# A change to a kernel

A Trainium2 kernel in Tile for eight cores. Each change is traced through the code before it is run; then its result is given, and at the end why.

## The inputs

From the reference program:

~~~python
kernel_name = 'mk_adaln_d1_jaxref_r4_fd6cbe'
~~~

The reference program's inputs, by name, type and shape, before any split over the cores:

~~~text
L0_attn_x: bfloat16 [2, 2048, 256]
L0_attn_Wq: bfloat16 [256, 256]
L0_attn_bq: bfloat16 [256]
L0_attn_Wk: bfloat16 [256, 256]
L0_attn_bk: bfloat16 [256]
L0_attn_Wv: bfloat16 [256, 256]
L0_attn_bv: bfloat16 [256]
L0_attn_Wo: bfloat16 [256, 256]
L0_attn_bo: bfloat16 [256]
L0_ffn_w_g: bfloat16 [256, 8]
L0_ffn_c_fc: bfloat16 [8, 256, 1024]
L0_ffn_c_proj: bfloat16 [8, 1024, 256]
L0_c: bfloat16 [2, 256]
L0_wmod: bfloat16 [256, 1536]
~~~

## The kernel

This version passes the check below.

~~~python
import numpy as np
import concourse.bass as bass
import concourse.tile as tile
from concourse import mybir
ACT = mybir.ActivationFunctionType
ALU = mybir.AluOpType
F32 = mybir.dt.float32
F16 = mybir.dt.float16
BF16 = mybir.dt.bfloat16
I32 = mybir.dt.int32
I16 = mybir.dt.int16
U32 = mybir.dt.uint32
GROUPS = [list(range(8))]
NQ = 512
CAP = 1280
NC16 = 784 + 256 + 256 + 2
KV = 2048 + 4 * 272
SC = float(np.sqrt(0.25 * 128.0 / np.log(2.0)))
EXPS = float(np.log(2.0) / 128.0)
DVE_EVERY = 5
LAG = 4
LAGV = 8
NWARM = 18
def input_shard_spec():
    return {
        "L0_attn_x": ("core_a", ("core_b", "hbm"), None),
        "L0_c": ("core_a", None),
    }
def _consts():
    pos = np.arange(2048, dtype=np.float32)
    inv = (1.0 / 10000.0 ** (np.arange(8, dtype=np.float32) / np.float32(8))).astype(np.float32)
    ang = pos[None, :] * inv[:, None]
    sin, cos = np.sin(ang).astype(np.float32) * SC, np.cos(ang).astype(np.float32) * SC
    tab = np.zeros((4, 128, 2, 512), np.float16)
    c16 = np.tile(cos, (16, 1))
    s16 = np.tile(sin, (16, 1))
    for q in range(4):
        tab[q, :, 0] = c16[:, 512 * q : 512 * q + 512]
        tab[q, :, 1] = s16[:, 512 * q : 512 * q + 512]
    c = np.zeros((128, NC16), np.float16)
    c[:, 0:128] = np.eye(128)
    c[:, 128:256] = np.triu(np.ones((128, 128)))
    for par in range(2):
        for h in range(4):
            for d in range(16):
                c[64 * par + 16 * h + d, 256 + 128 * par + 32 * h + d] = 1.0
                c[64 * par + 16 * h + d, 784 + 128 * par + 32 * h + (d + 8) % 16] = 1.0 if d < 8 else -1.0
            c[4 * par + h, 512 + 128 * par + 32 * h + 16] = 1.0
    for p in range(128):
        c[p, 768 + p // 16] = 1.0
    c[:, 776:784] = np.arange(8)
    c[:, 1040:1296] = np.arange(1, 257)
    c[:, 1296] = np.arange(1, 129)
    c[:, 1297] = np.arange(129, 257)
    f = np.zeros((128, 2), np.float32)
    f[16::32, 0] = -8.0
    f[:, 1] = 1e-5
    before = np.zeros((8, 128, 8), np.float32)
    for r in range(8):
        before[r, :, :r] = 1.0
    return tab, c, f, before
def kernel(tc: tile.TileContext, ins: dict, outs: list) -> None:
    nc = tc.nc
    x_d = ins["L0_attn_x"]
    out_d = outs[0]
    tab_np, c16_np, cf_np, bef_np = _consts()
    tab_d = nc.inline_tensor(tab_np, name="ropetab")
    c16_d = nc.inline_tensor(c16_np, name="consts16")
    cf_d = nc.inline_tensor(cf_np, name="constsf")
    bef_d = nc.inline_tensor(bef_np, name="before")
    pid = nc.sync.partition_id()
    with (
        tc.sbuf_pool(name="const", bufs=1) as cp,
        tc.sbuf_pool(name="work", bufs=2) as wp,
        tc.sbuf_pool(name="pt", bufs=10) as ptp,
        tc.sbuf_pool(name="ep", bufs=1) as ep,
        tc.psum_pool(name="sps", bufs=3) as sps,
        tc.psum_pool(name="acc", bufs=2) as accp,
    ):
        def ps_tile(name):
            return sps.tile([128, 1024], F32, name=name, tag="s")
        def ac_tile(name, dt=F32):
            return accp.tile([128, 512] if dt == F32 else [128, 1024], dt, name=name, tag="acc")
        x_sb = cp.tile([128, 4, 256], BF16, name="x_sb")
        nc.sync.dma_start(x_sb[:], x_d.rearrange("a (i p) d -> p (a i) d", p=128))
        rows = cp.tile([1, 5, 256], BF16, name="rows")
        nc.scalar.dma_start(rows[:, 0, :], ins["L0_c"][:, :])
        wmod = cp.tile([128, 2, 1536], BF16, name="wmod", tag="wmod")
        wmod_v = ins["L0_wmod"].rearrange("(k p) n -> p k n", p=128)
        nc.scalar.dma_start(wmod[:, :, 0:512], wmod_v[:, :, 0:512])
        c16 = cp.tile([128, NC16], F16, name="c16")
        nc.scalar.dma_start(c16[:], c16_d[:, :])
        ident = c16[:, 0:128]
        tri = c16[:, 128:256]
        sel = [c16[:, 256:384], c16[:, 384:512]]
        selr = [c16[:, 784:912], c16[:, 912:1040]]
        selm = [c16[0:8, 512:640], c16[0:8, 640:768]]
        hmask = c16[:, 768:776]
        iota8 = c16[:, 776:784]
        iota = c16[:, 1040:1296]
        tokid = c16[:, 1296:1298]
        W = {n: cp.tile([128, 2, 256], BF16, name="w" + n) for n in "kqvo"}
        def wload(eng, n):
            eng.dma_start(W[n][:], ins["L0_attn_W" + n].rearrange("(k p) n -> p k n", p=128))
        wload(nc.sync, "k")
        for i, n in ((0, "k"), (1, "q"), (2, "v"), (3, "o")):
            nc.gpsimd.dma_start(rows[:, 1 + i, :], ins["L0_attn_b" + n][:].unsqueeze(0))
        tabs = cp.tile([128, 2, NQ], F16, name="tabs", tag="tabs")
        nc.sync.dma_start(tabs[:], tab_d[bass.ds(pid % 4, 1), :, :, :].rearrange("a p t n -> p (a t) n"))
        wload(nc.sync, "q")
        cf = cp.tile([128, 2], F32, name="cf")
        nc.gpsimd.dma_start(cf[:], cf_d[:, :])
        wload(nc.sync, "v")
        nc.gpsimd.dma_start(wmod[:, :, 512:1536], wmod_v[:, :, 512:1536])
        wload(nc.gpsimd, "o")
        bef = cp.tile([128, 8], F32, name="bef")
        nc.sync.dma_start(bef[:], bef_d[bass.ds(pid, 1), :, :].rearrange("a p e -> p (a e)"))
        wg = cp.tile([128, 2, 8], BF16, name="wg")
        nc.gpsimd.dma_start(wg[:], ins["L0_ffn_w_g"].rearrange("(k p) e -> p k e", p=128))
        kb = cf[:, 0:1]
        one1 = cp.tile([1, 1], BF16, name="one1")
        nc.vector.memset(one1[:], 1.0)
        ones = cp.tile([128, 128], F16, name="ones")
        nc.vector.memset(ones[:], 1.0)
        ones1 = cp.tile([1, 128], BF16, name="ones1")
        nc.vector.memset(ones1[:], 1.0)
        warm = cp.tile([128, 512], F16, name="warm", tag="warm")
        nc.vector.memset(warm[:], 0.0)
        wps0 = sps.tile([128, 1024], F32, name="wps0", tag="s")
        def warm_up(n):
            for _ in range(n):
                nc.tensor.matmul(wps0[:, 0:512], warm[:, 0:128], warm[:], start=True, stop=True)
        warm_up(NWARM)
        epst = cp.tile([128, 2], F32, name="epst")
        nc.vector.memset(epst[:], 1e-5)
        epsb = epst[:, 0:1]
        nc.scalar.activation(epst[:, 1:2], epsb, ACT.Sqrt)
        mine = cp.tile([128, KV], F16, name="mine")
        mine_k = mine[:, 0:2048].rearrange("p (g n) -> p g n", g=4)
        mine_v = mine[:, 2048:KV].rearrange("p (k h c) -> p k h c", k=4, h=16)
        nc.gpsimd.memset(mine[:, 2048:KV], 1.0)
        every = cp.tile([128, 8, KV], F16, name="every", tag="xch")
        kvall = cp.tile([128, 3, KV], F16, name="kvall", tag="kh")
        qS = cp.tile([128, 4, 512], F16, name="qS", tag="qS")
        cps = ac_tile("cps")
        for g in range(2):
            nc.tensor.matmul(cps[:, g : g + 1], rows[:, 0, 128 * g : 128 * g + 128], one1[:], start=True, stop=True)
        ccol = cp.tile([128, 2], F32, name="ccol")
        nc.vector.tensor_copy(ccol[:], cps[:, 0:2])
        th = cp.tile([128, 2], F32, name="th")
        nc.scalar.activation(th[:], ccol[:], ACT.Tanh, scale=0.5)
        hc = cp.tile([128, 2], F32, name="hc")
        nc.vector.tensor_scalar(hc[:], th[:], 0.5, 0.5, op0=ALU.mult, op1=ALU.add)
        silu = cp.tile([128, 2], F16, name="silu")
        nc.vector.tensor_tensor(silu[:], hc[:], ccol[:], op=ALU.mult)
        mps = ac_tile("mps")
        def modcol(dst, chunk):
            for g in range(2):
                for k in range(2):
                    nc.tensor.matmul(
                        dst[:, g : g + 1],
                        wmod[:, k, 256 * chunk + 128 * g : 256 * chunk + 128 * g + 128],
                        silu[:, k : k + 1],
                        start=k == 0, stop=k == 1,
                    )
        modcol(mps[:, 0:2], 0)
        modcol(mps[:, 2:4], 1)
        mcol = cp.tile([128, 4], F32, name="mcol")
        nc.vector.tensor_copy(mcol[:, 0:2], mps[:, 0:2])
        nc.vector.tensor_scalar(mcol[:, 2:4], mps[:, 2:4], 1.0, None, op0=ALU.add)
        bps = ac_tile("bps")
        for r in range(3):
            for g in range(2):
                nc.tensor.matmul(bps[:, 2 * r + g : 2 * r + g + 1], rows[:, 1 + r, 128 * g : 128 * g + 128], one1[:], start=True, stop=True)
        bcol = cp.tile([128, 6], F32, name="bcol")
        nc.vector.tensor_copy(bcol[:], bps[:, 0:6])
        def run(gen):
            for _ in gen:
                pass
        def rsqrt(dst, var, n, nm):
            v = cp.tile([128, n], F32, name="rv" + nm)
            a = cp.tile([128, n], F32, name="ra" + nm)
            hi = cp.tile([128, n], I32, name="rh" + nm)
            y = cp.tile([128, n], I32, name="ry" + nm)
            u = cp.tile([128, n], F32, name="ru" + nm)
            nc.vector.tensor_scalar(v[:], var, 1e-5, None, op0=ALU.add)
            nc.vector.tensor_scalar(hi[:], v[:].bitcast(I32), 1, None, op0=ALU.arith_shift_right)
            nc.vector.tensor_scalar(a[:], v[:], -0.5, None, op0=ALU.mult)
            nc.vector.tensor_scalar(y[:], hi[:], -1.0, float(0x5F3759DF), op0=ALU.mult, op1=ALU.add)
            cur = y[:].bitcast(F32)
            for it in range(2):
                nc.vector.tensor_tensor(u[:], cur, cur, op=ALU.mult)
                nc.vector.tensor_tensor(u[:], u[:], a[:], op=ALU.mult)
                nxt = dst if it == 1 else cur
                nc.vector.scalar_tensor_tensor(nxt, u[:], 1.5, cur, op0=ALU.add, op1=ALU.mult)
        def layernorm_T(src_f, n, hT, sh, sc, nm, newton):
            mv = cp.tile([128, n, 2], F32, name="mv" + nm)
            for i in range(n):
                st = wp.tile([128, 6], F32, name="st")
                nc.vector.bn_stats(st[:], src_f(i))
                nc.vector.bn_aggr(mv[:, i, :], st[:])
            rs = cp.tile([128, n], F32, name="rs" + nm)
            if newton:
                rsqrt(rs[:], mv[:, :, 1], n, nm)
            else:
                sd = cp.tile([128, n], F32, name="sd" + nm)
                nc.scalar.activation(sd[:], mv[:, :, 1], ACT.Sqrt, bias=epsb)
                nc.vector.reciprocal(rs[:], sd[:])
            xn = (ptp if n == 4 else wp).tile([128, n, 256], F16, name="xn" + nm, tag="pt" if n == 4 else "xn")
            if n == 2:
                xnt[int(nm[1])] = xn
            for i in range(n):
                nc.vector.tensor_scalar(xn[:, i, :], src_f(i), mv[:, i, 0:1], rs[:, i : i + 1], op0=ALU.subtract, op1=ALU.mult)
            yield
            tp = ac_tile("tp" + nm, F16)
            tpv = tp[:, 0 : 256 * n].rearrange("p (g n) -> p g n", g=2)
            for i in range(n):
                for g in range(2):
                    nc.tensor.transpose(tpv[:, g, 128 * i : 128 * i + 128], xn[:, i, 128 * g : 128 * g + 128], ident)
            nc.vector.tensor_scalar(hT[:, 0, :], tpv[:, 0, :], sc[:, 0:1], sh[:, 0:1], op0=ALU.mult, op1=ALU.add)
            nc.scalar.activation(hT[:, 1, :], tpv[:, 1, :], ACT.Identity, bias=sh[:, 1:2], scale=sc[:, 1:2])
        hT = cp.tile([128, 2, 512], F16, name="hT", tag="hT")
        run(layernorm_T(lambda i: x_sb[:, i, :], 4, hT, mcol[:, 0:2], mcol[:, 2:4], "1", False))
        warm_up(8)
        def project(n, G, ps):
            for k in range(2):
                nc.tensor.matmul(ps, W[n][:, k, 128 * G : 128 * G + 128], hT[:, k, :], start=k == 0, stop=k == 1)
        def rope_spread(ps, ev, sp, extra):
            tt = ptp.tile([128, 2, 512], F16, name="tt", tag="pt")
            for a in range(2):
                nc.vector.tensor_tensor(tt[:, a, :], ev[:], tabs[:, a, :], op=ALU.mult)
            for par in range(2):
                o = sp[:, 512 * par : 512 * par + 512]
                nc.tensor.matmul(o, sel[par], tt[:, 0, :], start=True, stop=False)
                nc.tensor.matmul(o, selr[par], tt[:, 1, :], start=False, stop=extra is None)
                if extra is not None:
                    nc.tensor.matmul(o, selm[par], extra, start=False, stop=True)
        ksum = cp.tile([128, 2], F32, name="ksum")
        km = cp.tile([128, 2, 8], F16, name="km")
        kqev = cp.tile([128, 4, 512], F16, name="kqev", tag="kq")
        kev, qev = kqev[:, 0:2, :], kqev[:, 2:4, :]
        kps = ps_tile("kps")
        for G in range(2):
            project("k", G, kps[:, 512 * G : 512 * G + 512])
        qps = ps_tile("qps")
        for G in range(2):
            project("q", G, qps[:, 512 * G : 512 * G + 512])
        def do_k(G):
            nc.scalar.activation(kev[:, G, :], kps[:, 512 * G : 512 * G + 512], ACT.Identity, bias=bcol[:, G : G + 1])
            junk = wp.tile([128, 128], F16, name="junk")
            nc.scalar.activation(junk[:], kev[:, G, 0:512:4], ACT.Abs, accum_out=ksum[:, G : G + 1])
            nc.vector.tensor_scalar(km[:, G, :], hmask, ksum[:, G : G + 1], 1.0 / 128.0, op0=ALU.mult, op1=ALU.mult)
            sp = ps_tile("ksp")
            rope_spread(None, kev[:, G, :], sp, None)
            nc.scalar.activation(mine[:, 1024 * G : 1024 * G + 1024], sp[:], ACT.Identity, bias=kb)
        def do_q(G):
            nc.scalar.activation(qev[:, G, :], qps[:, 512 * G : 512 * G + 512], ACT.Identity, bias=bcol[:, 2 + G : 3 + G])
            aq = wp.tile([128, 512], F16, name="aq", tag="jk")
            nc.vector.tensor_scalar(aq[:].bitcast(I16), qev[:, G, :].bitcast(I16), 0x7FFF, None, op0=ALU.bitwise_and)
            mp = ac_tile("mp")
            nc.tensor.matmul(mp[0:8, :], km[:, G, :], aq[:], start=True, stop=True)
            mrow = wp.tile([8, 512], F16, name="mrow")
            nc.vector.tensor_scalar(mrow[:], mp[0:8, :], 1.42 * SC * SC / 8.0, None, op0=ALU.mult)
            sp = ps_tile("qsp")
            rope_spread(None, qev[:, G, :], sp, mrow[:])
            nc.vector.tensor_copy(qS[:, 2 * G : 2 * G + 2, :].rearrange("p a n -> p (a n)"), sp[:])
        do_k(0)
        do_q(0)
        do_k(1)
        vps = ps_tile("vps")
        for t in range(4):
            for k in range(2):
                nc.tensor.matmul(vps[:, 256 * t : 256 * t + 256], hT[:, k, 128 * t : 128 * t + 128], W["v"][:, k, :], start=k == 0, stop=k == 1)
        nc.scalar.copy(mine_v[:, :, :, 0:16], vps[:].rearrange("p (k h c) -> p k h c", k=4, h=16))
        with tc.collective(replica_groups=GROUPS, shared_outs=[every[:]], sems=1) as cc:
            (recv,) = cc.sems
            inc = cc.remote_dma_broadcast_einops(every[:], mine[:], remote_sem=recv, repeat="R p f -> S p R f")
            cc.wait_inc(recv, inc, acquire=[every[:]])
        do_q(1)
        base = (pid // 4) * 4
        for j in range(1, 4):
            slot = base + ((pid + j) % 4)
            last_copy = nc.sync.dma_start(kvall[:, j - 1, :], every[:, bass.ds(slot, 1), :].rearrange("p a f -> p (a f)"))
        wall = cp.tile([128, 2, 8, 2048], BF16, name="wall", tag="xch")
        wfc = wall[:, 0, :, :].rearrange("p e (k n) -> p e k n", k=2)
        wpj = wall[:, 1, :, :].rearrange("p e (k n) -> p e k n", k=8)
        for e in range(8):
            for eng_t, src in ((wfc, ins["L0_ffn_c_fc"]), (wpj, ins["L0_ffn_c_proj"])):
                w = nc.sync.dma_start(eng_t[:, e, :, :], src[e, :, :].rearrange("(k p) n -> p k n", p=128))
                tc.add_manual_dep(w.ins, last_copy.ins.name, mybir.DependencyInfo(mybir.DependencyClass.Sync, mybir.DependencyReason.DATA), reason="weights behind exchange")
        mcol2 = cp.tile([128, 4], F32, name="mcol2")
        gate = cp.tile([128, 2, 256], F32, name="gate")
        xb = cp.tile([128, 4, 256], F32, name="xb", tag="xy")
        wog = cp.tile([128, 2, 256], F16, name="wog")
        silb = cp.tile([128, 2, 128], F16, name="silb")
        bvc = cp.tile([128, 2, 128], F16, name="bvc")
        for k in range(2):
            nc.gpsimd.tensor_scalar(silb[:, k, :], ones[:], silu[:, k : k + 1], None, op0=ALU.mult)
            nc.gpsimd.tensor_scalar(bvc[:, k, :], ones[:], bcol[:, 4 + k : 5 + k], None, op0=ALU.mult)
        def late_setup():
            mps2 = ac_tile("mps2")
            modcol(mps2[:, 0:2], 3)
            modcol(mps2[:, 2:4], 4)
            nc.vector.tensor_copy(mcol2[:, 0:2], mps2[:, 0:2])
            nc.vector.tensor_scalar(mcol2[:, 2:4], mps2[:, 2:4], 1.0, None, op0=ALU.add)
            yield
            gcp = cp.tile([128, 512], F32, name="gcp", tag="hT")
            gsg = cp.tile([128, 512], F32, name="gsg", tag="gsg")
            gps = ac_tile("gps")
            for a, ch in enumerate((2, 5)):
                for k in range(2):
                    nc.tensor.matmul(gps[:, 256 * a : 256 * a + 256], silb[:, k, :], wmod[:, k, 256 * ch : 256 * ch + 256], start=k == 0, stop=k == 1)
            nc.vector.tensor_copy(gcp[:], gps[:])
            yield
            obp = ac_tile("obp")
            for k in range(2):
                nc.tensor.matmul(obp[:, 0:256], bvc[:, k, :], W["o"][:, k, :], start=k == 0, stop=False)
            nc.tensor.matmul(obp[:, 0:256], ones1[:], rows[:, 4, :], start=False, stop=True)
            obg = cp.tile([128, 256], F32, name="obg")
            nc.vector.tensor_copy(obg[:], obp[:, 0:256])
            nc.gpsimd.tensor_scalar(gsg[:], gcp[:], 0.0, 2.0, op0=ALU.is_ge, op1=ALU.mult)
            nc.gpsimd.tensor_scalar(gsg[:], gsg[:], -1.0, None, op0=ALU.add)
            nc.gpsimd.tensor_tensor(gcp[:], gcp[:], gsg[:], op=ALU.mult)
            nc.gpsimd.tensor_scalar(gcp[:], gcp[:], 0.25, None, op0=ALU.max)
            nc.gpsimd.tensor_tensor(gate[:].rearrange("p a n -> p (a n)"), gcp[:], gsg[:], op=ALU.mult)
            nc.gpsimd.tensor_tensor(obg[:], obg[:], gate[:, 0, :], op=ALU.mult)
            for i in range(4):
                nc.gpsimd.tensor_tensor(xb[:, i, :], x_sb[:, i, :], obg[:], op=ALU.add)
            for k in range(2):
                nc.gpsimd.tensor_tensor(wog[:, k, :], W["o"][:, k, :], gate[:, 0, :], op=ALU.mult)
        ctx = cp.tile([128, 4, 256], F16, name="ctx")
        lden = cp.tile([128, 4, 4, 4], F32, name="lden")
        part = cp.tile([128, 2, 4, 136], F32, name="part", tag="part")
        unit = [0]
        def ktile(j):
            return mine_k if j == 0 else kvall[:, j - 1, 0:2048].rearrange("p (g n) -> p g n", g=4)
        def vtile(j):
            v = mine[:, 2048:KV] if j == 0 else kvall[:, j - 1, 2048:KV]
            return v.rearrange("p (k h c) -> p k h c", k=4, h=16)
        def exp_vector(pt, s):
            i0 = ep.tile([128, 2, 512], I16, name="i0")
            m0 = ep.tile([128, 2, 512], I16, name="m0")
            z0 = ep.tile([128, 2, 512], F16, name="z0")
            z1 = ep.tile([128, 2, 512], F16, name="z1")
            for a in range(2):
                nc.vector.tensor_scalar(i0[:, a, :], s[:, 512 * a : 512 * a + 512], 16256.0, 0.0, op0=ALU.add, op1=ALU.max)
            for a in range(2):
                nc.vector.tensor_scalar(m0[:, a, :], i0[:, a, :], 127, None, op0=ALU.bitwise_and)
            for a in range(2):
                nc.vector.tensor_scalar(z0[:, a, :], m0[:, a, :], -128.0, 0.00269, op0=ALU.add, op1=ALU.mult)
            for a in range(2):
                nc.vector.tensor_tensor(z1[:, a, :], z0[:, a, :], m0[:, a, :], op=ALU.mult)
            for a in range(2):
                nc.vector.tensor_tensor(pt[:, 512 * a : 512 * a + 512].bitcast(I16), z1[:, a, :], i0[:, a, :], op=ALU.add)
        class Group:
            def __init__(self, hf, g, n, done):
                self.hf, self.g, self.left, self.done, self.acc = hf, g, n, done, None
        def attention(hf, js, done, vec_at, hooks=()):
            pend = []
            last = [None, None]
            def pv(item):
                gr, j, t, hp, pt, _ = item
                start = gr.acc is None
                if start:
                    gr.acc = accp.tile([128, 2, 4, 17], F32, name="acc", tag="acc")
                vv = vtile(j)
                for h2 in range(2):
                    for t2 in range(2):
                        for qt in range(2):
                            nc.tensor.matmul(
                                gr.acc[:, qt, 2 * hp + h2, :],
                                pt[:, h2, t2, 128 * qt : 128 * qt + 128],
                                vv[:, t + t2, 4 * gr.g + 2 * hp + h2, :],
                                start=start, stop=True, skip_group_check=True,
                            )
                            start = False
                gr.left -= 1
                if gr.left == 0:
                    gr.done(gr.hf, gr.g, gr.acc)
            now = 0
            for g in range(4):
                kts = [(j, t) for j in js for t in (0, 2)]
                gr = Group(hf, g, 2 * len(kts), done)
                for j, t in kts:
                    kk = ktile(j)
                    for hp in range(2):
                        s = ps_tile("sc")
                        for t2 in range(2):
                            for h2 in range(2):
                                h = 2 * hp + h2
                                last[0] = nc.tensor.matmul(
                                    s[:, 512 * h2 + 256 * t2 : 512 * h2 + 256 * t2 + 256],
                                    kk[32 * h : 32 * h + 17, g, 128 * (t + t2) : 128 * (t + t2) + 128],
                                    qS[32 * h : 32 * h + 17, g, 256 * hf : 256 * hf + 256],
                                    start=True, stop=True,
                                )
                        pt = ptp.tile([128, 2, 2, 256], BF16, name="pt", tag="pt")
                        ptf = pt[:].rearrange("p a t n -> p (a t n)")
                        vec = now in vec_at
                        if vec:
                            exp_vector(ptf, s)
                        else:
                            last[1] = nc.scalar.activation(ptf, s[:], ACT.Exp, scale=EXPS)
                        pend.append((gr, j, t, hp, pt, now + (LAGV if vec else LAG)))
                        now += 1
                        if now in hooks:
                            next(hooks[now], None)
                    for it in [x for x in pend if x[5] <= now]:
                        pend.remove(it)
                        pv(it)
            for it in pend:
                pv(it)
            return last
        def finish(hf, g, acc, addp):
            tot = wp.tile([128, 2, 4, 17], F32, name="tot")
            tf, af = tot[:].rearrange("p a b c -> p (a b c)"), acc[:].rearrange("p a b c -> p (a b c)")
            if addp:
                nc.vector.tensor_tensor(tf, af, part[:, hf, g, :], op=ALU.add)
            else:
                nc.vector.tensor_copy(tf, af)
            ld = lden[:, 2 * hf : 2 * hf + 2, g, :]
            nc.vector.tensor_copy(ld, tot[:, :, :, 16])
            rl = wp.tile([128, 2, 4], F32, name="rl")
            nc.vector.reciprocal(rl[:], ld)
            nc.vector.tensor_tensor(
                ctx[:, 2 * hf : 2 * hf + 2, 64 * g : 64 * g + 64].rearrange("p q (h c) -> p q h c", h=4),
                tot[:, :, :, 0:16],
                rl[:].unsqueeze(3).to_broadcast([128, 2, 4, 16]),
                op=ALU.mult,
            )
        def save(hf, g, acc):
            nc.vector.tensor_copy(part[:, hf, g, :], acc[:].rearrange("p a b c -> p (a b c)"))
        x2 = cp.tile([128, 4, 256], F32, name="x2")
        h2T = cp.tile([128, 2, 512], F16, name="h2T")
        top = cp.tile([128, 4, 8], F32, name="top")
        topi = cp.tile([128, 4, 8], U32, name="topi")
        oh = cp.tile([128, 4, 2, 8], F16, name="oh")
        pr = cp.tile([128, 4, 2], F32, name="pr")
        rank = cp.tile([128, 4, 2, 8], F32, name="rank")
        rlm = cp.tile([128, 4, 8], F32, name="rlm")
        lcnt = cp.tile([128, 2, 8], F32, name="lcnt")
        xnt = {}
        OH, h2g, ys = [None, None], [None, None], [None, None]
        def gather(hf, shift):
            if OH[hf] is None:
                OH[hf] = cp.tile([128, 2, 8, 128], F16, name=f"OH{hf}", tag=("wmod", "part")[hf])
                h2g[hf] = cp.tile([128, 2, 1024], F16, name=f"h2g{hf}", tag=("h2g0", "xy")[hf])
            r = rlm[:, 2 * hf : 2 * hf + 2, :]
            if shift:
                r2 = wp.tile([128, 2, 8], F32, name="r2")
                nc.vector.tensor_scalar(r2[:], r, -float(shift), None, op0=ALU.add)
                r = r2[:]
            for e in range(8):
                nc.gpsimd.tensor_scalar(OH[hf][:, 1, e, :], iota[:, 0:128], r[:, 1, e : e + 1], None, op0=ALU.is_equal)
            for e in (0, 4):
                nc.vector.tensor_tensor(
                    OH[hf][:, 0, e : e + 4, :], iota[:, 0:128].unsqueeze(1).to_broadcast([128, 4, 128]),
                    r[:, 0, e : e + 4].unsqueeze(2).to_broadcast([128, 4, 128]), op=ALU.is_equal,
                )
            for d in range(2):
                yield
                ps = ps_tile("gp")
                for q4 in range(2):
                    for i in range(2):
                        nc.tensor.matmul(
                            ps[:, 512 * q4 : 512 * q4 + 512], xnt[hf][:, i, 128 * d : 128 * d + 128],
                            OH[hf][:, i, 4 * q4 : 4 * q4 + 4, :].rearrange("p e s -> p (e s)"), start=i == 0, stop=i == 1,
                        )
                if d == 0:
                    nc.vector.tensor_scalar(h2g[hf][:, d, :], ps[:], mcol2[:, 2 + d : 3 + d], mcol2[:, d : d + 1], op0=ALU.mult, op1=ALU.add)
                else:
                    nc.scalar.activation(h2g[hf][:, d, :], ps[:], ACT.Identity, bias=mcol2[:, d : d + 1], scale=mcol2[:, 2 + d : 3 + d])
        def pair(hf, e0, behind=None):
            if ys[hf] is None:
                ys[hf] = cp.tile([128, 8, 256], F16, name=f"y{hf}", tag=("kq", "qS")[hf])
            hids = []
            for e in (e0, e0 + 1):
                ps = ps_tile("f1")
                for m in range(8):
                    for k in range(2):
                        mm = nc.tensor.matmul(ps[:, 128 * m : 128 * m + 128], wfc[:, e, k, 128 * m : 128 * m + 128], h2g[hf][:, k, 128 * e : 128 * e + 128], start=k == 0, stop=k == 1)
                        if behind is not None:
                            follow(mm, behind[0])
                hid = ptp.tile([128, 8, 128], F16, name="hid", tag="pt")
                ge = nc.scalar.activation(hid[:].rearrange("p a n -> p (a n)"), ps[:], ACT.Gelu)
                if behind is not None:
                    follow(ge, behind[1])
                hids.append(hid)
            f2 = ac_tile("f2")
            for a, e in enumerate((e0, e0 + 1)):
                for m in range(8):
                    nc.tensor.matmul(f2[:, 256 * a : 256 * a + 256], hids[a][:, m, :], wpj[:, e, m, :], start=m == 0, stop=m == 7)
            nc.vector.tensor_tensor(
                ys[hf][:, e0 : e0 + 2, :], f2[:].rearrange("p (a n) -> p a n", a=2),
                gate[:, 1, :].unsqueeze(1).to_broadcast([128, 2, 256]), op=ALU.mult,
            )
        def follow(a, b):
            tc.add_manual_dep(a.ins, b.ins.name, mybir.DependencyInfo(mybir.DependencyClass.NoSync, mybir.DependencyReason.DATA), reason="experts behind attention")
        def combine(hf, dst):
            tw = ac_tile("tw")
            for e in range(8):
                for i in range(2):
                    nc.tensor.matmul(tw[:, 2 * e : 2 * e + 2], OH[hf][:, i, e, :], wtr[:, 2 * hf + i, e, :], start=i == 0, stop=i == 1)
            tws = wp.tile([128, 16], F32, name="tws")
            nc.vector.tensor_copy(tws[:], tw[:, 0:16])
            S = [ptp.tile([128, 4, 256], F16, name="S", tag="pt") for _ in range(2)]
            for e in range(8):
                nc.vector.tensor_scalar(S[e // 4][:, e % 4, :], iota, tws[:, 2 * e : 2 * e + 1], tws[:, 2 * e + 1 : 2 * e + 2], op0=ALU.is_equal, op1=ALU.mult)
            out = ac_tile("mo")
            for i in range(2):
                for e in range(8):
                    nc.tensor.matmul(out[:, 256 * i : 256 * i + 256], S[e // 4][:, e % 4, 128 * i : 128 * i + 128], ys[hf][:, e, :], start=e == 0, stop=e == 7)
            x = x2[:, 2 * hf : 2 * hf + 2, :].rearrange("p t n -> p (t n)")
            nc.vector.tensor_tensor(x if dst is None else dst, out[:], x, op=ALU.add)
        def after(hf):
            ts = (2 * hf, 2 * hf + 1)
            ctv = ac_tile("ctp", F16)[:, 0:512].rearrange("p (g n) -> p g n", g=2)
            ctxT = wp.tile([128, 2, 256], F16, name="ctxT")
            for g in range(2):
                for i, t in enumerate(ts):
                    nc.tensor.transpose(ctv[:, g, 128 * i : 128 * i + 128], ctx[:, t, 128 * g : 128 * g + 128], ident)
            nc.vector.tensor_copy(ctxT[:], ctv)
            yield
            wps = ac_tile("wps")
            for i, t in enumerate(ts):
                for k in range(2):
                    nc.tensor.matmul(wps[:, 256 * i : 256 * i + 256], ctxT[:, k, 128 * i : 128 * i + 128], wog[:, k, :], start=k == 0, stop=k == 1)
            nc.vector.tensor_tensor(x2[:, ts[0] : ts[0] + 2, :], wps[:].rearrange("p (t n) -> p t n", t=2), xb[:, ts[0] : ts[0] + 2, :], op=ALU.add)
            yield
            yield from layernorm_T(lambda i: x2[:, ts[i], :], 2, h2T[:, :, 256 * hf : 256 * hf + 256], mcol2[:, 0:2], mcol2[:, 2:4], f"2{hf}", True)
            yield
            lps = ac_tile("lps")
            for i, t in enumerate(ts):
                for k in range(2):
                    nc.tensor.matmul(lps[:, 8 * i : 8 * i + 8], h2T[:, k, 128 * t : 128 * t + 128], wg[:, k, :], start=k == 0, stop=k == 1)
            lg = wp.tile([128, 2, 8], F32, name="lg")
            nc.vector.tensor_copy(lg[:].rearrange("p a b -> p (a b)"), lps[:, 0:16])
            for i, t in enumerate(ts):
                nc.vector.max(top[:, t, :], lg[:, i, :])
                nc.vector.max_index(topi[:, t, :], top[:, t, :], lg[:, i, :])
            yield
            t0, t1 = ts[0], ts[0] + 2
            tif = wp.tile([128, 2, 2], F32, name="tif")
            nc.vector.tensor_copy(tif[:], topi[:, t0:t1, 0:2])
            for i, t in enumerate(ts):
                for k in range(2):
                    nc.vector.tensor_scalar(oh[:, t, k, :], iota8, tif[:, i, k : k + 1], None, op0=ALU.is_equal)
            dl = wp.tile([128, 2], F32, name="dl")
            nc.vector.tensor_tensor(dl[:], top[:, t0:t1, 0], top[:, t0:t1, 1], op=ALU.subtract)
            tth = wp.tile([128, 2], F32, name="tth")
            nc.scalar.activation(tth[:], dl[:], ACT.Tanh, scale=0.5)
            nc.vector.tensor_scalar(pr[:, t0:t1, 0], tth[:], 0.5, 0.5, op0=ALU.mult, op1=ALU.add)
            nc.vector.tensor_scalar(pr[:, t0:t1, 1], tth[:], -0.5, 0.5, op0=ALU.mult, op1=ALU.add)
            yield
            rps = ac_tile("rps")
            for i, t in enumerate(ts):
                for tt in range(t + 1):
                    nc.tensor.matmul(
                        rps[:, 16 * i : 16 * i + 16], tri if tt == t else ones[:],
                        oh[:, tt, :, :].rearrange("p k e -> p (k e)"), start=tt == 0, stop=tt == t,
                    )
            mm = wp.tile([128, 2, 8], F16, name="mm")
            nc.vector.tensor_tensor(mm[:], oh[:, t0:t1, 0, :], oh[:, t0:t1, 1, :], op=ALU.add)
            nc.tensor.matmul(rps[:, 32:40], tri, mm[:, 0, :], start=True, stop=True)
            nc.tensor.matmul(rps[:, 40:48], ones[:], mm[:, 0, :], start=True, stop=False)
            nc.tensor.matmul(rps[:, 40:48], tri, mm[:, 1, :], start=False, stop=True)
            for i in range(2):
                nc.tensor.matmul(rps[:, 48:56], ones[:], mm[:, i, :], start=i == 0, stop=i == 1)
            nc.vector.tensor_tensor(rlm[:, t0:t1, :], rps[:, 32:48].rearrange("p (t e) -> p t e", t=2), mm[:], op=ALU.mult)
            nc.vector.tensor_copy(rank[:, t0:t1, :, :].rearrange("p t k e -> p (t k e)"), rps[:, 0:32])
            nc.vector.tensor_copy(lcnt[:, hf, :], rps[:, 48:56])
            yield
            yield from gather(hf, 0)
        fast = lambda hf, g, acc: finish(hf, g, acc, True)
        attention(0, [0], save, range(9, 16, DVE_EVERY))
        attention(1, [0], save, range(0, 16, DVE_EVERY))
        ls = late_setup()
        attention(0, [1, 2, 3], fast, range(1, 46, DVE_EVERY), {u: ls for u in (14, 17, 20)})
        run(ls)
        a0 = after(0)
        behind = attention(1, [1, 2, 3], fast, [1] + list(range(8, 26, 7)) + list(range(28, 46, DVE_EVERY)), {u: a0 for u in range(5, 38, 3)})
        run(a0)
        okt = cp.tile([128, 64], F32, name="okt")
        okh = cp.tile([128, 64], F32, name="okh")
        ldf = lden[:].rearrange("p a b c -> p (a b c)")
        nc.vector.tensor_scalar(okt[:], ldf, 1e-27, None, op0=ALU.is_ge)
        nc.vector.tensor_scalar(okh[:], ldf, 1e35, None, op0=ALU.is_le)
        ok2 = cp.tile([128, 64], F16, name="ok2")
        nc.vector.tensor_tensor(ok2[:], okt[:], okh[:], op=ALU.mult)
        okp = ac_tile("okp")
        nc.tensor.matmul(okp[:, 0:64], ones[:], ok2[:], start=True, stop=True)
        oks = cp.tile([128, 1], F32, name="oks")
        nc.vector.reduce_sum(oks[:], okp[:, 0:64], axis=mybir.AxisListType.X)
        oki = cp.tile([128, 1], I32, name="oki")
        nc.vector.tensor_copy(oki[:], oks[:])
        pair(0, 0, behind)
        okv = nc.values_load(oki[0:1, 0:1], min_val=0, max_val=8192)
        with tc.If(okv < 8192):
            kga = [ptp.tile([128, 2, 512], F16, name="kg", tag="pt") for _ in range(2)]
            qg = cp.tile([128, 512], F16, name="qg", tag="warm")
            vg = cp.tile([128, 16, 4, 17], F16, name="vg", tag="tabs")
            with tc.For_i(0, 4, 1) as gi:
                nc.vector.tensor_copy(qg[:], qS[:, bass.ds(gi, 1), :].rearrange("p a n -> p (a n)"))
                for j in range(4):
                    nc.vector.tensor_copy(kga[j // 2][:, j % 2, :], ktile(j)[:, bass.ds(gi, 1), :].rearrange("p a n -> p (a n)"))
                    nc.vector.tensor_copy(vg[:, 4 * j : 4 * j + 4, :, :], vtile(j)[:, :, bass.ds(gi * 4, 4), :])
                mx = wp.tile([128, 4, 4], F32, name="mx")
                for h in range(4):
                    for qt in range(4):
                        m2 = wp.tile([128, 2], F32, name="m2")
                        for jj in range(2):
                            s = ps_tile("smx")
                            for a in range(2):
                                nc.tensor.matmul(
                                    s[:, 512 * a : 512 * a + 512],
                                    qg[32 * h : 32 * h + 16, 128 * qt : 128 * qt + 128],
                                    kga[jj][32 * h : 32 * h + 16, a, :],
                                    start=True, stop=True,
                                )
                            nc.vector.reduce_max(m2[:, jj : jj + 1], s[:], axis=mybir.AxisListType.X)
                        nc.vector.tensor_tensor(mx[:, qt, h : h + 1], m2[:, 0:1], m2[:, 1:2], op=ALU.max)
                mxh = wp.tile([128, 4, 4], F16, name="mxh")
                nc.vector.tensor_scalar(mxh[:], mx[:], 0.125, None, op0=ALU.mult)
                mtp = ac_tile("mtp", F16)
                for qt in range(4):
                    nc.tensor.transpose(mtp[0:4, 128 * qt : 128 * qt + 128], mxh[:, qt, :], ident)
                mtr = wp.tile([4, 512], F16, name="mtr")
                nc.vector.tensor_copy(mtr[:], mtp[0:4, 0:512])
                for h in range(4):
                    nc.sync.dma_start(qg[32 * h + 16 : 32 * h + 17, :], mtr[h : h + 1, :])
                acc = accp.tile([128, 4, 4, 17], F32, name="accs", tag="acc")
                for kt in range(16):
                    for hp in range(2):
                        s = ps_tile("ss")
                        for h2 in range(2):
                            h = 2 * hp + h2
                            nc.tensor.matmul(
                                s[:, 512 * h2 : 512 * h2 + 512],
                                kga[kt // 8][32 * h : 32 * h + 17, (kt // 4) % 2, 128 * (kt % 4) : 128 * (kt % 4) + 128],
                                qg[32 * h : 32 * h + 17, :],
                                start=True, stop=True,
                            )
                        pt = ptp.tile([128, 2, 512], BF16, name="pts", tag="pt")
                        nc.scalar.activation(pt[:].rearrange("p a n -> p (a n)"), s[:], ACT.Exp, scale=EXPS)
                        for h2 in range(2):
                            for qt in range(4):
                                nc.tensor.matmul(
                                    acc[:, qt, 2 * hp + h2, :],
                                    pt[:, h2, 128 * qt : 128 * qt + 128],
                                    vg[:, kt, 2 * hp + h2, :],
                                    start=kt == 0 and hp == 0 and h2 == 0 and qt == 0, stop=True, skip_group_check=True,
                                )
                tot = wp.tile([128, 4, 4, 17], F32, name="tots")
                nc.vector.tensor_copy(tot[:], acc[:])
                rl = wp.tile([128, 4, 4], F32, name="rls")
                nc.vector.reciprocal(rl[:], tot[:, :, :, 16])
                res = wp.tile([128, 4, 4, 16], F16, name="res")
                nc.vector.tensor_tensor(res[:], tot[:, :, :, 0:16], rl[:].unsqueeze(3).to_broadcast([128, 4, 4, 16]), op=ALU.mult)
                nc.vector.tensor_copy(ctx[:, :, bass.ds(gi * 64, 64)], res[:].rearrange("p q h c -> p q (h c)"))
            run(after(0))
            pair(0, 0)
        a1 = after(1)
        for u in range(6):
            for _ in range(2):
                next(a1, None)
            if u % 2 == 1:
                pair(0, u + 1)
        run(a1)
        rps = ac_tile("cps2")
        for t in range(4):
            nc.tensor.matmul(rps[:, 0:16], ones[:], oh[:, t, :, :].rearrange("p k e -> p (k e)"), start=t == 0, stop=t == 3)
        cnt = cp.tile([128, 16], F32, name="cnt")
        nc.vector.tensor_copy(cnt[:], rps[:, 0:16])
        cnts = cp.tile([128, 8, 16], F32, name="cnts")
        with tc.collective(replica_groups=GROUPS, shared_outs=[cnts[:]], sems=1) as cc:
            (recv,) = cc.sems
            inc = cc.remote_dma_broadcast_einops(cnts[:], cnt[:], remote_sem=recv, repeat="R p f -> S p R f")
            cc.wait_inc(recv, inc, acquire=[cnts[:]])
        off = cp.tile([128, 2, 8], F32, name="off")
        tmpc = cp.tile([128, 8, 16], F32, name="tmpc")
        nc.vector.tensor_tensor(tmpc[:], cnts[:], bef[:].unsqueeze(2).to_broadcast([128, 8, 16]), op=ALU.mult)
        nc.vector.reduce_sum(off[:].rearrange("p k e -> p (k e)"), tmpc[:].rearrange("p r c -> p c r"), axis=mybir.AxisListType.X)
        tot1 = cp.tile([128, 8], F32, name="tot1")
        nc.vector.reduce_sum(tot1[:], cnts[:, :, 0:8].rearrange("p r c -> p c r"), axis=mybir.AxisListType.X)
        nc.vector.tensor_tensor(off[:, 1, :], off[:, 1, :], tot1[:], op=ALU.add)
        wtr = cp.tile([128, 4, 8, 2], F16, name="wtr")
        for t in range(4):
            keep = wp.tile([128, 2, 8], F32, name="keep")
            nc.vector.tensor_tensor(keep[:], rank[:, t, :, :], off[:], op=ALU.add)
            kz = wp.tile([128, 2, 8], F32, name="kz")
            nc.vector.scalar_tensor_tensor(kz[:], keep[:], CAP + 0.5, oh[:, t, :, :], op0=ALU.is_lt, op1=ALU.mult)
            w1 = wp.tile([128, 8], F32, name="w1")
            nc.vector.tensor_scalar(w1[:], kz[:, 0, :], pr[:, t, 0:1], None, op0=ALU.mult)
            nc.vector.scalar_tensor_tensor(wtr[:, t, :, 1], kz[:, 1, :], pr[:, t, 1:2], w1[:], op0=ALU.mult, op1=ALU.add)
            nc.vector.tensor_copy(wtr[:, t, :, 0], tokid[:, t % 2 : t % 2 + 1].to_broadcast([128, 8]))
        ovf = cp.tile([128, 1], F32, name="ovf")
        nc.vector.reduce_max(ovf[:], lcnt[:].rearrange("p a e -> p (a e)"), axis=mybir.AxisListType.X)
        ovi = cp.tile([128, 1], I32, name="ovi")
        nc.vector.tensor_copy(ovi[:], ovf[:])
        ovv = nc.values_load(ovi[0:1, 0:1], min_val=0, max_val=256)
        for e in (0, 2):
            pair(1, e)
        with tc.If(ovv > 128):
            for hf in range(2):
                run(gather(hf, 128))
                for e in (0, 2, 4, 6):
                    pair(hf, e)
                combine(hf, None)
            for hf in range(2):
                run(gather(hf, 0))
                for e in (0, 2, 4, 6)[: 4 - 2 * hf]:
                    pair(hf, e)
        full2 = cp.tile([128, 2, 8, 512], BF16, name="full2", tag="kh")
        for hf in range(2):
            yo = cp.tile([128, 512], BF16, name=f"yo{hf}", tag=("hT", "gsg")[hf])
            if hf == 1:
                for e in (4, 6):
                    pair(1, e)
            combine(hf, yo[:])
            full = full2[:, hf, :, :]
            with tc.collective(replica_groups=GROUPS, shared_outs=[full], sems=1) as cc:
                (recv,) = cc.sems
                inc = cc.remote_dma_broadcast_einops(full, yo[:], remote_sem=recv, repeat="R p f -> S p R f")
                cc.wait_inc(recv, inc, acquire=[full])
            for i, eng in enumerate((nc.sync, nc.scalar)):
                eng.dma_start(
                    out_d.rearrange("b (q i p) d -> p (b q) i d", q=4, p=128)[:, :, 2 * hf + i, :],
                    full[:, :, 256 * i : 256 * i + 256],
                )
~~~

## The check

Each version is built for the chip and then run in the instruction-level simulator with its race detector on. The run must end, and the outputs must be finite and agree with the reference within bounds. A version can fail by a data race, a semaphore race, a deadlock, NaN or inf, wrong values, a read of memory that it has not written, or a refusal by the build. The simulator fills memory that was never written with NaN and refuses most reads of bytes that still belong to an earlier tile. Tile gives a tile its slot at its first write; tiles of one tag take their slots in the order in which the code first writes them, while other ready work may be reordered; a deadlock over slots is found when the kernel is built.

## Change 1, to the kernel above

~~~diff
--- before.py
+++ after.py
@@ -17,7 +17,7 @@
 KV = 2048 + 4 * 272
 SC = float(np.sqrt(0.25 * 128.0 / np.log(2.0)))
 EXPS = float(np.log(2.0) / 128.0)
-DVE_EVERY = 5
+DVE_EVERY = 9
 LAG = 4
 LAGV = 8
 NWARM = 18
@@ -73,7 +73,7 @@
         tc.sbuf_pool(name="const", bufs=1) as cp,
         tc.sbuf_pool(name="work", bufs=2) as wp,
         tc.sbuf_pool(name="pt", bufs=10) as ptp,
-        tc.sbuf_pool(name="ep", bufs=1) as ep,
+        tc.sbuf_pool(name="ep", bufs=2) as ep,
         tc.psum_pool(name="sps", bufs=3) as sps,
         tc.psum_pool(name="acc", bufs=2) as accp,
     ):
@@ -331,38 +331,42 @@
         ctx = cp.tile([128, 4, 256], F16, name="ctx")
         lden = cp.tile([128, 4, 4, 4], F32, name="lden")
         part = cp.tile([128, 2, 4, 136], F32, name="part", tag="part")
-        unit = [0]
+        gcount = [0]
+        accb = ac_tile("accb")
         def ktile(j):
             return mine_k if j == 0 else kvall[:, j - 1, 0:2048].rearrange("p (g n) -> p g n", g=4)
         def vtile(j):
             v = mine[:, 2048:KV] if j == 0 else kvall[:, j - 1, 2048:KV]
             return v.rearrange("p (k h c) -> p k h c", k=4, h=16)
-        def exp_vector(pt, s):
+        def exp_vector(pt, s, pool):
             i0 = ep.tile([128, 2, 512], I16, name="i0")
             m0 = ep.tile([128, 2, 512], I16, name="m0")
             z0 = ep.tile([128, 2, 512], F16, name="z0")
-            z1 = ep.tile([128, 2, 512], F16, name="z1")
+            mul = nc.gpsimd if pool else nc.vector
             for a in range(2):
                 nc.vector.tensor_scalar(i0[:, a, :], s[:, 512 * a : 512 * a + 512], 16256.0, 0.0, op0=ALU.add, op1=ALU.max)
             for a in range(2):
                 nc.vector.tensor_scalar(m0[:, a, :], i0[:, a, :], 127, None, op0=ALU.bitwise_and)
             for a in range(2):
-                nc.vector.tensor_scalar(z0[:, a, :], m0[:, a, :], -128.0, 0.00269, op0=ALU.add, op1=ALU.mult)
+                mul.tensor_scalar(z0[:, a, :], m0[:, a, :], -128.0, 0.00269, op0=ALU.add, op1=ALU.mult)
             for a in range(2):
-                nc.vector.tensor_tensor(z1[:, a, :], z0[:, a, :], m0[:, a, :], op=ALU.mult)
-            for a in range(2):
-                nc.vector.tensor_tensor(pt[:, 512 * a : 512 * a + 512].bitcast(I16), z1[:, a, :], i0[:, a, :], op=ALU.add)
+                mul.tensor_tensor(z0[:, a, :], z0[:, a, :], m0[:, a, :], op=ALU.mult)
+            def last():
+                for a in range(2):
+                    nc.vector.tensor_tensor(pt[:, 512 * a : 512 * a + 512].bitcast(I16), z0[:, a, :], i0[:, a, :], op=ALU.add)
+            return last
         class Group:
             def __init__(self, hf, g, n, done):
                 self.hf, self.g, self.left, self.done, self.acc = hf, g, n, done, None
-        def attention(hf, js, done, vec_at, hooks=()):
-            pend = []
+        def attention(hf, js, done, vec_at, hooks=(), pool=True):
+            pend, fin = [], []
             last = [None, None]
             def pv(item):
                 gr, j, t, hp, pt, _ = item
-                start = gr.acc is None
-                if start:
-                    gr.acc = accp.tile([128, 2, 4, 17], F32, name="acc", tag="acc")
+                if gr.acc is None:
+                    gcount[0] = (gcount[0] + 1) % 3
+                    gr.acc = accb[:, 136 * gcount[0] : 136 * gcount[0] + 136].rearrange("p (a b c) -> p a b c", a=2, b=4)
+                    nc.vector.memset(gr.acc, 0.0)
                 vv = vtile(j)
                 for h2 in range(2):
                     for t2 in range(2):
@@ -371,9 +375,8 @@
                                 gr.acc[:, qt, 2 * hp + h2, :],
                                 pt[:, h2, t2, 128 * qt : 128 * qt + 128],
                                 vv[:, t + t2, 4 * gr.g + 2 * hp + h2, :],
-                                start=start, stop=True, skip_group_check=True,
+                                start=False, stop=True, skip_group_check=True,
                             )
-                            start = False
                 gr.left -= 1
                 if gr.left == 0:
                     gr.done(gr.hf, gr.g, gr.acc)
@@ -398,22 +401,27 @@
                         ptf = pt[:].rearrange("p a t n -> p (a t n)")
                         vec = now in vec_at
                         if vec:
-                            exp_vector(ptf, s)
+                            fin.append((now + (4 if pool else 0), exp_vector(ptf, s, pool)))
                         else:
                             last[1] = nc.scalar.activation(ptf, s[:], ACT.Exp, scale=EXPS)
                         pend.append((gr, j, t, hp, pt, now + (LAGV if vec else LAG)))
+                        for f in [x for x in fin if x[0] <= now]:
+                            fin.remove(f)
+                            f[1]()
+                        for it in [x for x in pend if x[5] <= now]:
+                            pend.remove(it)
+                            pv(it)
                         now += 1
                         if now in hooks:
                             next(hooks[now], None)
-                    for it in [x for x in pend if x[5] <= now]:
-                        pend.remove(it)
-                        pv(it)
+            for f in fin:
+                f[1]()
             for it in pend:
                 pv(it)
             return last
         def finish(hf, g, acc, addp):
             tot = wp.tile([128, 2, 4, 17], F32, name="tot")
-            tf, af = tot[:].rearrange("p a b c -> p (a b c)"), acc[:].rearrange("p a b c -> p (a b c)")
+            tf, af = tot[:].rearrange("p a b c -> p (a b c)"), acc.rearrange("p a b c -> p (a b c)")
             if addp:
                 nc.vector.tensor_tensor(tf, af, part[:, hf, g, :], op=ALU.add)
             else:
@@ -429,7 +437,7 @@
                 op=ALU.mult,
             )
         def save(hf, g, acc):
-            nc.vector.tensor_copy(part[:, hf, g, :], acc[:].rearrange("p a b c -> p (a b c)"))
+            nc.vector.tensor_copy(part[:, hf, g, :], acc.rearrange("p a b c -> p (a b c)"))
         x2 = cp.tile([128, 4, 256], F32, name="x2")
         h2T = cp.tile([128, 2, 512], F16, name="h2T")
         top = cp.tile([128, 4, 8], F32, name="top")
@@ -572,14 +580,17 @@
             yield
             yield from gather(hf, 0)
         fast = lambda hf, g, acc: finish(hf, g, acc, True)
-        attention(0, [0], save, range(9, 16, DVE_EVERY))
-        attention(1, [0], save, range(0, 16, DVE_EVERY))
-        ls = late_setup()
-        attention(0, [1, 2, 3], fast, range(1, 46, DVE_EVERY), {u: ls for u in (14, 17, 20)})
-        run(ls)
-        a0 = after(0)
-        behind = attention(1, [1, 2, 3], fast, [1] + list(range(8, 26, 7)) + list(range(28, 46, DVE_EVERY)), {u: a0 for u in range(5, 38, 3)})
-        run(a0)
+        E = mybir.EngineType
+        vec = lambda lo, hi: [u for u in range(lo, hi) if (u * 2) % DVE_EVERY < 2]
+        if True:
+            attention(0, [0], save, range(4, 16, 6), pool=False)
+            attention(1, [0], save, range(0, 16, 6), pool=False)
+            ls = late_setup()
+            attention(0, [1, 2, 3], fast, vec(0, 44), {u: ls for u in (14, 18, 22)})
+            run(ls)
+            a0 = after(0)
+            behind = attention(1, [1, 2, 3], fast, vec(0, 44), {u: a0 for u in range(6, 44, 4)})
+            run(a0)
         okt = cp.tile([128, 64], F32, name="okt")
         okh = cp.tile([128, 64], F32, name="okh")
         ldf = lden[:].rearrange("p a b c -> p (a b c)")
~~~

### Trace

1. Hunks in order.
   - `DVE_EVERY` goes from 5 to 9 and is now used only by the lambda `vec`.
   - `ep` goes from one to two buffers; the `z1` tag is gone.
   - `accb = ac_tile("accb")` takes one tile of tag "acc" (PSUM, 2 slots), and `gcount` replaces `unit`.
   - `exp_vector` puts two of its five steps on GpSimd when `pool` is set, works in place in `z0`, and returns the final add as `last`.
   - `pv` takes a 136-column region of `accb`, memsets it, and uses `start=False` throughout.
   - The flush loop moves inside the `hp` loop, and `fin` holds delayed adds.
   - `finish` and `save` read `acc` as an access pattern.
   - The `vec_at` sets and hook positions change.

2. Names and types. `gr.acc` is now the result of `accb[...].rearrange(...)`, so `acc.rearrange` without `[:]` fits both consumers, and `gr.acc[:, qt, 2 * hp + h2, :]` gives 17 columns. The outer lambda `vec` is shadowed inside `attention` by a local that is assigned before it is read. `last` inside `exp_vector` is separate from the list in `attention`. `unit` has no remaining reader in the shown code. `E` is unused.

3. Region bounds. `gcount` runs 1, 2, 0, 1, ..., so regions start at columns 136, 272, 0. The highest column is 272+136=408, under 512, so the whole of `accb` is one 2 KiB bank.

4. Do two live groups ever share a region? For `js=[0]` a group has 4 units. Group g is first consumed no earlier than unit 4g+4 and last no later than 4g+3+8=4g+11. Group g+3 starts at 4g+16 or later. For `js=[1,2,3]` a group has 12 units, which is looser. Each call drains `pend` before the next call begins. A region's `done` read is therefore traced before its next memset, and the tracked dependency orders them.

5. Accumulation bits. With no `first_mm`, is the sum right if the bank's bits are mixed from earlier tiles? The Trainium skill (PSUM) says VectorE writes leave `has_written` alone, and that on trn2 a memset to 0.0 with no `first_mm` on any matmul is safe: a set bit adds to zero, a clear bit overwrites zero and sets it. The first matmul on each 17-column block follows `nc.vector.memset(gr.acc, 0.0)`, and later ones accumulate. No matmul in `accb` uses start=True, so no group clears a neighbour's bits. Other "acc" tiles sit in the other bank, and their `first_mm` clears only that bank. Columns 408 to 511 are never read.

6. Bank collisions. DVE memsets or reads one region while PE writes another in the same bank. Both accesses belong to the single tensor `accb`, and the framework serializes any same-bank pair of two engines within one tensor. This costs time but leaves no unordered pair.

7. Slots of "acc". `accb` holds one of two slots from its first memset until the last `finish` of the fourth attention call. Everything else in that span must live in the remaining slot. In `late_setup`, `mps2` is copied out, then `gps` into `gcp`, then `obp` into `obg`. In `after(0)`, the order is `ctp`, `wps`, `tp20`, `lps`, `rps`, each evacuated before the next is written. `rps` waits for `mm`, which comes from `oh` and needs no PSUM. `mp` of `do_q(1)` is first written before `accb`. `okp`, `f2` and the slow path's `mtp` and `accs` come after the last access of `accb`. No cycle is found.

8. Delayed adds. For a unit u with pool on, `fin` fires at u+4 and `pv` at u+8. At each unit the `fin` loop runs before the `pend` loop, and at the end `for f in fin` precedes `for it in pend`. With `pool=False` the add fires in the same unit. Thus `pt` is always written before `pv` reads it. `pend.remove` compares tuples that differ in `(gr, j, t, hp)`, so it removes the intended item.

9. `ep` slots. `(u * 2) % 9 < 2` gives 0, 5, 9, 14, 18, 23, 27, 32, 36, 41. Gaps are 5 and 4. At u=9 the new `i0` is written before the add of unit 5 is traced, which makes two live tiles, and two buffers exist. At u=14 unit 9's add was traced at 13. Last trip: 41 fires at 45, with 36 long finished. The limit of two is met but not exceeded. In the `pool=False` calls each unit releases its own tiles.

10. `pt` slots. A vec unit's `pt` is first written at u+4, after those of u+1 to u+4. Live tiles are about five ordinary ones plus one or two vec ones, under 10. The consumer of unit u+1 runs at u+5 and does not wait for the late tile. `hid` tiles come after the whole call. `behind[1]` is the activation of unit 47, since the last vec unit is 41, so `follow` gets real instructions.

11. Are the GpSimd operands legal? `z0`, `m0` and `pt` are SBUF; `s` in PSUM is read only by `nc.vector`. Scalars are immediates. The in-place multiply reads and writes the same elements in the same partition. The two consecutive Pool instructions cover the same partitions, so each Q7 core reads what it wrote, and the framework adds the waits. Values: (m-128)·0.00269 lies in -0.344 to 0, times m reaches about -11, fine for F16. `z1` was F16 too, so the result is unchanged. The final add still produces I16 bits on DVE.

12. Space. `ep` grows from 4×2048=8192 to 3×2×2048=12288 bytes. The rest: constants about 154,100, `work` about 16,500, `pt` 20,480. The total is near 203,400 against about 212,800, a margin above 9 KiB. PSUM is 6+2=8 banks, unchanged.

13. Hooks. `ls` has three segments, with hooks at 14, 18, 22. `a0` has ten segments with hooks 6, 10, ..., 42, and `run(a0)` finishes any remainder. `OH0` reuses tag "wmod" only in segment 8 of `a0`, after the hook at 18 has traced the last `wmod` reads. `OH1` on tag "part" comes after every `finish`. The four calls still cover both halves and all four key tiles, and `gr.left` still counts 4 or 12.

14. Weighing. No certain fault was found. The riskiest new access is the `start=False` accumulation into three regions sharing one bank. It is closed by `nc.vector.memset(gr.acc, 0.0)`, the absence of any start=True in `accb`, and same-bank serialization within one tensor. The residual risk is a slot cycle with one free "acc" slot, or a builder objection to the mixed-dtype GpSimd operands. The forecast is a pass.

Verdict before the run: it passes the check (chance of passing: 83 in 100).

### Result

The version passed the check.

## Why change 1 passed

A near version deadlocked:

~~~text
concourse.bass_interp.DeadlockException: Deadlock detected!
Tile rps_2417 (needed by I-2418, InstMatmult from kernel.py::565) is waiting for a slot of tag 'acc' of pool 'acc' (bufs=2); all of that tag's slots are held by acc_2140, acc_2393.
If the tiles on a line above must be live at the same time, raise bufs= for their tag or give some of them another tag.
Core 0, ins I-2419, InstMatmult from kernel.py::565 deadlocked waiting for instruction I-2418, InstMatmult from kernel.py::565 to start in instruction I-2419
Core 0, ins I-2420, InstMatmult from kernel.py::565 deadlocked waiting for instruction I-2419, InstMatmult from kernel.py::565 to start in instruction I-2420
[cut]
~~~

From that version to this one (the hunks that bear on the fault; 2 others are left out):

~~~diff
--- before.py
+++ after.py
@@ -332,5 +332,6 @@
         lden = cp.tile([128, 4, 4, 4], F32, name="lden")
         part = cp.tile([128, 2, 4, 136], F32, name="part", tag="part")
-        unit = [0]
+        gcount = [0]
+        accb = ac_tile("accb")
         def ktile(j):
             return mine_k if j == 0 else kvall[:, j - 1, 0:2048].rearrange("p (g n) -> p g n", g=4)
@@ -363,7 +364,8 @@
             def pv(item):
                 gr, j, t, hp, pt, _ = item
-                start = gr.acc is None
-                if start:
-                    gr.acc = accp.tile([128, 2, 4, 17], F32, name="acc", tag="acc")
+                if gr.acc is None:
+                    gcount[0] = (gcount[0] + 1) % 3
+                    gr.acc = accb[:, 136 * gcount[0] : 136 * gcount[0] + 136].rearrange("p (a b c) -> p a b c", a=2, b=4)
+                    nc.vector.memset(gr.acc, 0.0)
                 vv = vtile(j)
                 for h2 in range(2):
@@ -374,7 +376,6 @@
                                 pt[:, h2, t2, 128 * qt : 128 * qt + 128],
                                 vv[:, t + t2, 4 * gr.g + 2 * hp + h2, :],
-                                start=start, stop=True, skip_group_check=True,
+                                start=False, stop=True, skip_group_check=True,
                             )
-                            start = False
                 gr.left -= 1
                 if gr.left == 0:
@@ -582,5 +583,5 @@
         E = mybir.EngineType
         vec = lambda lo, hi: [u for u in range(lo, hi) if (u * 2) % DVE_EVERY < 2]
-        with tc.manual_schedule(engines={E.PE, E.Activation, E.DVE, E.Pool}):
+        if True:
             attention(0, [0], save, range(4, 16, 6), pool=False)
             attention(1, [0], save, range(0, 16, 6), pool=False)
~~~

The easiest place to break is tag "acc", with two slots, where attention groups overlap while `after(0)` runs inside them. In the fourth `attention` call a group has 12 units. Unit 23, a vector unit of group 1, is consumed at 31; unit 24, the first of group 2, at 28. The seventh segment of `a0`, which writes `rps`, falls on the hook at 30. With `gr.acc = accp.tile(...)` per group, both groups hold a slot there and `rps` would be a third tile. The message says this: `rps_2417` waits while `acc_2140` and `acc_2393` hold the slots; that they are groups 1 and 2 is likely.

Here `accb = ac_tile("accb")` takes one slot for all groups, which rotate over three 136-column regions, so every helper uses the other slot. Sharing a bank is sound because `nc.vector.memset(gr.acc, 0.0)` comes before matmuls with `start=False`; the Trainium skill's PSUM page allows that on trn2.

The near version also kept its order with `tc.manual_schedule`, replaced here by `if True:`. That likely stopped unit 23's matmuls from moving ahead of `rps`. The base kernel had overlapping per-group tiles without that block and passed. Neither edit alone is run. The slot rule comes from the message and the check's text.

The trace in hindsight. The forecast was right. Step 7 decided it: `accb` keeps one slot and the helpers pass through the other, each evacuated before the next. It did not work out the overlap at the hook at 30, which is what made the shared tile matter.

Step 10 is false in "`pt` is first written at u+4, after those of u+1 to u+4": for units 5, 14, 23 and 32, unit u+4 is itself a vector unit, so unit 9's `pt` is written at 13, after unit 5's at 9. The count stays under 10.

The result settles both doubts of step 14: no slot cycle, and the build accepts the mixed-dtype GpSimd operands. Step 12's constants total was stated without its terms.

To carry over. When helper work is hooked between overlapping accumulation groups, count at each hook the groups still awaiting late matmuls plus the helper's own tile against the tag's slots, above all where the issue order is fixed. If overlapping groups share a PSUM bank instead, check on trn2 either that each region is zeroed first and no matmul there uses `start=True`, or that only the first matmul issued in that bank and quadrant uses it and the groups keep to disjoint columns.
